# A change to a kernel

A Trainium2 kernel in raw Bass. Each change is traced through the code before it is run; then its result is given, and at the end why.

## The inputs

From the reference program:

~~~python
kernel_name = 'mk_decoder_postln_d1_seqx_r8_96b1c9'
~~~

The reference program's inputs, by name, type and shape:

~~~text
x: float32 [8, 128, 512]
ctx_1024: float32 [8, 128, 128]
mask_SxS2_ff0: float32 [128, 128]
L0_attn_attn_qkvw: float32 [512, 1536]
L0_attn_attn_qkvb: float32 [1536]
L0_attn_attn_ow: float32 [512, 512]
L0_attn_attn_ob: float32 [512]
L0_ffn_weight: float32 [512, 512]
L0_ffn_bias: float32 [512]
L0_ffn_gate_w: float32 [8, 512]
L0_ffn_in_channel_scale: float32 [8, 512]
L0_ffn_out_channel_scale: float32 [8, 512]
~~~

## The kernel

This version passes the check below. Parts that the changes do not touch are left out, as marked.

~~~python
from contextlib import ExitStack
import concourse.bass as bass
from concourse import mybir
F32 = mybir.dt.float32
F32R = mybir.dt.float32r
BF16 = mybir.dt.bfloat16
ALU = mybir.AluOpType
ACT = mybir.ActivationFunctionType
AX = mybir.AxisListType
P = 128
B = 8
GB = 2
NG = B // GB
TOK = GB * P
H = 512
KT = H // P
HEADS = 32
HD = H // HEADS
KVH = 8
HT = P // HD
E = 8
NPART = 3
SR = 6 * HD
SM = SR + NPART
VW = 32
NP = 2
NPB = 4
CONSTANTS = [("C", 0, "small")] + [("C", 0, "swt", k) for k in range(KT)]
EPS = 1e-5
LOWEST = -3.0e38
QBLK = 3 * H
def steps(table):
    out = []
    for token in table.split():
        name, _, index = token[2:].partition(":")
        out.append((token[0], int(token[1] == "'"), name, *(int(k) for k in index.split(",") if k)))
    return out
FIRST = steps("""
    C.w:0 A.xt:0 C.small A.xt:1 C.w:1 A.q:0 C.mask A.q:1 C.ow C.w:2 A.q:2 A.ldq A.q:3 A.v:1 A.lc A.v:0 C.swt:3 A.s:0,0
    A.s:0,1 C.swt:0 A.ldk A.s:0,2 A.s:0,3 A.s:0,4 A.s:0,5 A.s:0,6 A.s:0,7 A.s:1,0 A.s:1,1 A.s:1,2 A.s:1,3 A.s:1,4
    A.mt:0 A.s:1,5 A.s:1,6 A.s:1,7 C.swt:1 C.sign C.scales A.st:0,0 C.swt:2 A.st:0,1 A.st:0,2 C.rows A.pv:0,0 A.st:0,3
    A.pv:0,1 A.st:0,4 A.mt:1 A.pv:0,2 A.st:0,5 A.pv:0,3 A.st:0,6 A.pv:0,4 A.xb A.st:0,7 A.pv:0,5 A.st:1,0 A.pv:0,6
    A.st:1,1 A.pv:0,7 A.ot:0,0 A.st:1,2 A.ot:0,1 A.pv:1,0 A.st:1,3 A.pv:1,1 A.ct:0 A.st:1,4 A.pv:1,2 A.st:1,5 A.pv:1,3
    A.op:0 A.n1:0 A.st:1,6 A.pv:1,4 B.cp:0 A.st:1,7 A.pv:1,5 A.pv:1,6 A.pv:1,7 B.cp:1
""")
MIDDLE = steps("""
    A'ot:1,0 A.xt:0 A.xt:1 A'ot:1,1 B'ctx:0 B'ldc:0 B'ctx:1 B'xt:0 A'ct:1 A.q:0 A'op:1 A'n1:1 B'ldc:1 B'ldx:0 A.lc
    A.q:1 B'xt:1 A.q:2 A.ldq B'ldx:1 B's:0,0 B's:0,1 B's:0,2 A.q:3 B's:0,3 B's:0,4 B's:0,5 B's:0,6 B's:0,7 A.ldk A.v:0
    B's:1,0 B's:1,1 B's:1,2 B'mt:0 B's:1,3 B's:1,4 B's:1,5 A.v:1 B's:1,6 B'st:0,0 B's:1,7 B'st:0,1 A.s:0,0 B'st:0,2
    A.s:0,1 A.s:0,2 A.s:0,3 B'mt:1 A.s:0,4 A.xb B'st:0,3 A.s:0,5 B'st:0,4 B'pv:0,0 B'st:0,5 A.s:0,6 B'st:0,6 A.s:0,7
    A.s:1,0 A.s:1,1 B'st:0,7 A.s:1,2 A.s:1,3 B'st:1,0 B'pv:0,1 A.s:1,4 A.s:1,5 B'st:1,1 A.mt:0 B'st:1,2 A.s:1,6
    B'ot:0,0 B'st:1,3 B'ot:0,1 B'st:1,4 B'pv:1,0 B'st:1,5 A.s:1,7 B'st:1,6 B'n2:0 A.st:0,0 B'st:1,7 B'pv:1,1 A.mt:1
    B'ot:1,0 B'ot:1,1 A.st:0,1 A.st:0,2 B'n2:1 A.pv:0,0 A.st:0,3 B'cx:0 A.pv:0,1 A.st:0,4 A.pv:0,2 A.st:0,5 A.pv:0,3
    B'cx:1 A.st:0,6 A.pv:0,4 B'rl:1 B'rl:0 A.st:0,7 A.pv:0,5 B'rt:0 A.st:1,0 B'rt:1 A.pv:0,6 A.st:1,1 A.pv:0,7 B'rr:0
    A.st:1,2 A.pv:1,0 A.ot:0,0 A.ot:0,1 A.st:1,3 A.pv:1,1 A.st:1,4 A.pv:1,2 B'rr:1 A.ct:0 B.cp:0 A.st:1,5 A.pv:1,3
    B'is:1 B'is:0 A.st:1,6 A.op:0 B'os:0 A.pv:1,4 A.n1:0 B'os:1 B'ff:0 A.st:1,7 A.pv:1,5 B'ff:1 A.pv:1,6 A.pv:1,7
    B'n3:0 B.cp:1 B'n3:1
""")
LAST = steps("""
    A'ot:1,0 A'ot:1,1 B'ctx:0 B'xt:0 A'ct:1 B'ldx:0 A'op:1 A'n1:1 B'ldc:0 B'ctx:1 B'xt:1 B's:0,0 B'ldx:1 B's:0,1
    B's:0,2 B'ldc:1 B's:0,3 B's:0,4 B's:0,5 B's:0,6 B's:0,7 B's:1,0 B'mt:0 B's:1,1 B's:1,2 B's:1,3 B's:1,4 B's:1,5
    B's:1,6 B's:1,7 B'st:0,0 B'st:0,1 B'st:0,2 B'st:0,3 B'st:0,4 B'pv:0,0 B'mt:1 B'st:0,5 B'st:0,6 B'st:0,7 B'st:1,0
    B'pv:0,1 B'st:1,1 B'ot:0,0 B'st:1,2 B'st:1,3 B'ot:0,1 B'st:1,4 B'pv:1,0 B'n2:0 B'st:1,5 B'st:1,6 B'ot:1,0 B'st:1,7
    B'pv:1,1 B'ot:1,1 B'cx:0 B'rl:0 B'rt:0 B'cx:1 B'n2:1 B'rr:0 B'rl:1 B'rt:1 B'is:0 B'os:0 B'rr:1 B'is:1 B'ff:0
    B'os:1 B'ff:1 B'n3:0 B'n3:1
""")
TURNS = [(0, FIRST)] + [(t, MIDDLE) for t in range(1, NG)] + [(NG, LAST)]
NO_BANK = ("xb", "lc", "cp", "ldq", "ldk", "ldx", "ldc", "n1", "n2", "n3", "w", "ow", "mask", "sign", "rows", "scales")
class Ring:
    def __init__(self, threads, full, empty):
        self.full, self.empty = full, empty
        self.slot = {}
        self.count = {}
        places = {thread: [x[2:] for x in turn if x[0] == thread and x[2] not in NO_BANK + ("pv",)]
                  for thread, turn in (("A", MIDDLE), ("B", MIDDLE), ("C", CONSTANTS))}
        uses = [0] * 4
        for t, turn in TURNS:
            for thread, lag, *unit in turn:
                if thread not in threads or unit[0] in NO_BANK or thread == "A" and unit[0] == "pv" and unit[2] % 4:
                    continue
                unit = ("pv", unit[1], unit[2] // 4) if thread == "A" and unit[0] == "pv" else tuple(unit)
                if unit not in self.slot:
                    self.slot[unit] = (3 if unit[0] == "pv" else places[thread].index(unit) % 3, lag)
                k = self.slot[unit][0]
                self.count[unit, t] = uses[k]
                uses[k] += 1
    def before(self, i, unit):
        return self.count[unit, i + self.slot[unit][1]]
    def bank(self, *name):
        return self.slot[name][0]
    def wait_full(self, eng, i, *name):
        eng.wait_ge(self.full[self.bank(*name)], self.before(i, name) + 1)
    def wait_emptied(self, eng, i, *name):
        eng.wait_ge(self.empty[self.bank(*name)], self.before(i, name) + 1)
    def wait_free(self, eng, i, *name):
        n = self.before(i, name)
        if n > 0:
            eng.wait_ge(self.empty[self.bank(*name)], n)
    def is_full(self, *name):
        return self.full[self.bank(*name)], 1
    def is_empty(self, *name):
        return self.empty[self.bank(*name)], 1
def decoder_layer(nc, x, ctx_1024, mask, qkvw, qkvb, ow, ob, fw, fb, gate_w, in_cs, out_cs, out, scr_q, scr_k, scr_x, scr_c):
    es = ExitStack()
    with es:
        def sb(name, shape, dt):
            return es.enter_context(nc.sbuf_tensor(name, shape, dt))
        def sem(name):
            return es.enter_context(nc.semaphore(name))
# ... lines 110 to 127 left out
        pick = sb("pick", [4 * E, 2], F32)
        half = sb("half", [P, 2], F32)
        x_in = sb("x_in", [P, GB, H], F32)
        xb = sb("xb", [P, GB, H], F32)
# ... lines 132 to 135 left out
        qp = sb("qp", [P, NPART, KT, TOK], BF16)
        kp = sb("kp", [P, NPART, KT, TOK], BF16)
        wide_a = sb("wide_a", [P, 2, H], F32)
        va = sb("va", [P, GB, HEADS, VW], F32)
        pa = sb("pa", [P, NP, H], F32)
        nma = sb("nma", [P, GB, HEADS], F32)
        npa = sb("npa", [P, GB, NPART, HEADS], BF16)
        nra = sb("nra", [P, 2, HEADS], F32)
        mra = sb("mra", [NPART * HEADS, GB, P], BF16)
        cH = sb("cH", [P, KT, P], F32R)
        cL = sb("cL", [P, KT, P], F32R)
        rda = sb("rda", [P, HEADS], F32)
        x1 = sb("x1", [P, GB, H], F32)
        sta = sb("sta", [P, 6], F32)
        mva = sb("mva", [P, GB, 2], F32)
        rsa = sb("rsa", [P, GB, 2], F32)
        c_in = sb("c_in", [P, GB, P], F32)
        c_perm = sb("c_perm", [P, GB, P], F32)
        xp = sb("xp", [P, NPART, GB * KT * P], BF16)
        qx = sb("qx", [P, GB, HT, KT, P], BF16)
        kx = sb("kx", [P, GB, KVH, P], BF16)
        rc = sb("rc", [P, P], F32)
        cp = sb("cp", [P, GB, NPART, P], BF16)
        wide_b = sb("wide_b", [P, 2, H], F32)
        vx = sb("vx", [P, GB, KVH, VW], F32)
        pb = sb("pb", [P, NPB, H], F32)
        nmb = sb("nmb", [P, GB, HEADS], F32)
        npb = sb("npb", [P, GB, NPART, HEADS], BF16)
        nrb = sb("nrb", [P, 2, HEADS], F32)
        mrb = sb("mrb", [NPART * HEADS, GB, P], BF16)
        rdb = sb("rdb", [P, HEADS], F32)
        x2 = sb("x2", [P, GB, H], F32)
        stb = sb("stb", [P, 6], F32)
        mvb = sb("mvb", [P, GB, 2], F32)
        rsb = sb("rsb", [P, GB, 2], F32)
        lg = sb("lg", [E, TOK], F32)
        nl = sb("nl", [P, GB], F32)
        el = sb("el", [P, GB, E], F32)
        sl = sb("sl", [P, GB], F32)
        rl = sb("rl", [P, GB], F32)
        rt = sb("rt", [P, GB, E], F32)
        rtH = sb("rtH", [P, GB, E], F32R)
        rts = sb("rts", [P, GB, 4, E], F32)
        rT = sb("rT", [4 * E, TOK], F32R)
        def at(name, shape, dt, host, skip=0):
            return nc.alloc_sbuf_tensor_at(name, shape, dt, offset=nc.lookup_mloc(host).addr + skip)
        KB = 1024
        one_row = at("one_row", [NPART, TOK], BF16, cH)
        wraw = at("wraw", [P, KT, QBLK], F32, qs)
        oraw = at("oraw", [P, KT, H], F32, qx)
# ... lines 186 to 190 left out
        cslo = at("cslo", [4 * E, H], F32, wide_b, 2 * KB)
        graw = at("graw", [E, H], F32, x2)
        braw = at("braw", [2 * KT, P], F32, x2, 2 * KB)
        bperm = at("bperm", [2 * KT, P], F32, x2, 3 * KB)
        def per_seq(name, dt, quarter):
            return [at(f"{name}{b}", [P, KT, P], dt, qx, (8 * b + 2 * quarter) * KB) for b in range(GB)]
# ... lines 197 to 200 left out
        bank_a = [es.enter_context(nc.psum_tensor(f"bank_a{k}", [P, H], F32)) for k in range(4)]
        bank_b = [es.enter_context(nc.psum_tensor(f"bank_b{k}", [P, H], F32)) for k in range(4)]
        ra = Ring("A", [sem(f"full_a{k}") for k in range(4)], [sem(f"empty_a{k}") for k in range(4)])
        rb = Ring("BC", [sem(f"full_b{k}") for k in range(4)], [sem(f"empty_b{k}") for k in range(4)])
        def pa_bank(*name):
            return bank_a[ra.bank(*name)]
        def pb_bank(*name):
            return bank_b[rb.bank(*name)]
# ... lines 209 to 221 left out
        ln_a, rstd_step_a, rstd_a, x1_made = sem("ln_a"), sem("rstd_step_a"), sem("rstd_a"), sem("x1_made")
        def seq_sems(*names):
            return [[sem(f"{n}{b}") for b in range(GB)] for n in names]
# ... lines 225 to 230 left out
        ln_b, rstd_step_b, rstd_b, x2_made, x2_biased = seq_sems("ln_b", "rstd_step_b", "rstd_b", "x2_made", "x2_biased")
        top_made, route_step, route_made = seq_sems("top_made", "route_step", "route_made")
        zh_made, zl_made, y_made, out_stored = seq_sems("zh_made", "zl_made", "y_made", "out_stored")
        def permuted(ap):
            return ap.rearrange("p (h d) -> p d h", d=HD)
        def by_head(ap):
            return ap.rearrange("p (m h d) -> p m h d", m=KT, d=HD)
        def tile_permuted(ap):
            return ap.rearrange("p (m d h) -> p m h d", m=KT, d=HD)
        def tokens(b):
            return slice(b * P, (b + 1) * P)
        def w_views(dst, src, kt, blk):
            to, of = dst[:, kt, blk * H:(blk + 1) * H], src[:, kt, blk * H:(blk + 1) * H]
            if blk == 2:
                return to, of
            return to.rearrange("p (m d h) -> p m d h", m=KT, d=HD), of.rearrange("p (m h d) -> p m d h", m=KT, d=HD)
        block = es.enter_context(nc.Block())
        @block.sync
        def _(sp):
            def load_x(i):
                sp.dma_start(x_in[:], x[GB * i:GB * (i + 1)].rearrange("b p f -> p b f")).then_inc(x_loaded, 16)
            def load_c(i):
                sp.dma_start(c_in[:], ctx_1024[GB * i:GB * (i + 1)].rearrange("b p f -> p b f")).then_inc(c_loaded, 16)
            def stack(dst, scratch, lows_first, done):
                n = 2 if lows_first else 0
                for row, first, last in ((0, 0, NPART), (3, n // 2, n // 2 + 2), (5, n, n + 1)):
                    src = scratch[first * HD:last * HD]
                    sp.dma_start(dst[row * HD:(row + last - first) * HD], src).then_inc(done, 16)
            wv = qkvw.rearrange("(kt p) n -> p kt n", p=P)
            sp.dma_start(wraw[:, :, 0:H], wv[:, :, 0:H]).then_inc(ld_w[0], 16)
# ... lines 261 to 265 left out
            sp.dma_start(oraw[:], ow.rearrange("(kt p) n -> p kt n", p=P)).then_inc(ld_ow, 16)
            sp.dma_start(fraw[:], fw.rearrange("(ot p) n -> p ot n", p=P)).then_inc(ld_fw, 16)
            sp.dma_start(obias[:], ob.partition_broadcast(P)).then_inc(ld_ob, 16)
            sp.dma_start(mraw[:], mask).then_inc(ld_mask, 16)
# ... lines 270 to 273 left out
            for t, turn in TURNS:
                for thread, lag, *step in turn:
# ... lines 276 to 319 left out
                    elif name == "mt":
# ... lines 321 to 323 left out
                        for c in range(NPART):
                            row = dst[SR + c:SR + c + 1, :, :, tokens(b)] if thread == "A" else dst[SR + c:SR + c + 1, b]
                            sp.dma_start(row.rearrange("r h m t -> r (h m) t"),
                                         src[c * HEADS:(c + 1) * HEADS, b, :]).then_inc(done, 16)
                    elif thread == "A" and name == "lc":
                        if i > 0:
# ... lines 330 to 343 left out
                    elif thread == "B" and name == "n3":
                        b = step[1]
                        sp.wait_ge(y_made[b], i + 1)
                        sp.dma_start(out[GB * i + b], x2[:, b, :]).then_inc(out_stored[b], 16)
            for b in range(GB):
                sp.wait_ge(out_stored[b], 16 * NG)
        @block.gpsimd
        def _(pool):
            pool.memset(idf[:], 0.0).then_inc(ident_step, 1)
            pool.wait_ge(ident_step, 1)
            pool.affine_select(out=idf[:], in_=idf[:], compare_op=ALU.not_equal, fill=1.0, base=0,
                               pattern=[[-1, P]], channel_multiplier=1).then_inc(idents, 1)
            pool.memset(half[:], -0.5).then_inc(picks, 1)
            pool.memset(va[:], 1.0).then_inc(ones_a, 1)
            pool.memset(pick[:, 0:1], 0.0).then_inc(picks, 1)
# ... lines 359 to 363 left out
            pool.memset(one_row[:], 1.0).then_inc(ones_row, 1)
            pool.wait_ge(idents, 1)
            pool.tensor_copy(idb[:], idf[:]).then_inc(idents, 1)
            def split_max(i, b, base, ring, nm, np_, nr, steps_done, parts_done):
                ring.wait_emptied(pool, i, "s", b, HT - 1)
                pool.tensor_copy(np_[:, b, 0, :], nm[:, b, :]).then_inc(steps_done, 1)
                pool.wait_ge(steps_done, base + 1)
                pool.tensor_tensor(nr[:, 0, :], nm[:, b, :], np_[:, b, 0, :], ALU.subtract).then_inc(steps_done, 1)
                pool.wait_ge(steps_done, base + 2)
                pool.tensor_copy(np_[:, b, 1, :], nr[:, 0, :]).then_inc(steps_done, 1)
                pool.wait_ge(steps_done, base + 3)
                pool.tensor_tensor(np_[:, b, 2, :], nr[:, 0, :], np_[:, b, 1, :], ALU.subtract).then_inc(parts_done, 1)
            def rstd(n, mv, rs, stats, step_done, done):
                pool.wait_ge(stats, 3 * n + 3)
                pool.tensor_scalar(rs[:, 0:1], mv[:, 1:2], EPS, None, ALU.add).then_inc(step_done, 1)
                pool.wait_ge(step_done, n + 1)
                pool.tensor_tensor(rs[:, 1:2], rs[:, 0:1], half[:, 0:1], ALU.pow).then_inc(done, 1)
            for t, turn in TURNS:
                for thread, lag, *step in turn:
                    i = t - lag
                    name = step[0]
                    if thread == "A" and name == "xb":
                        pool.wait_ge(x_loaded, 16 * (i + 1))
                        if i == 0:
                            pool.wait_ge(ld_ob, 16)
                        else:
                            ra.wait_emptied(pool, i - 1, "op", 1)
                        for b in range(GB):
                            pool.tensor_tensor(xb[:, b, :], x_in[:, b, :], obias[:], ALU.add).then_inc(xb_made, 1)
                    elif thread == "A" and name == "q":
                        j = step[1]
                        part, slot = (qp[:, 0], j) if j < 2 else (kp[:, 2], j - 2)
                        pool.wait_ge(a_second, 4 * i + j + 1)
                        mid = (qp if j < 2 else kp)[:, 1, 2 * slot:2 * slot + 2, :]
                        pool.tensor_tensor(part[:, 2 * slot:2 * slot + 2, :], wide_a[:, j % 2].rearrange("p (m t) -> p m t", m=2),
                                           mid, ALU.subtract).then_inc(a_third, 1)
                    elif thread == "A" and name == "mt":
                        split_max(i, step[1], 3 * (GB * i + step[1]), ra, nma, npa, nra, max_split_a, max_parts_a)
                    elif thread == "A" and name == "op":
                        rstd(GB * i + step[1], mva[:, step[1]], rsa[:, step[1]], ln_a, rstd_step_a, rstd_a)
                    elif thread == "B" and name == "xt":
                        b = step[1]
                        pool.wait_ge(b_second[b], i + 1)
                        own = slice(b * H, (b + 1) * H)
                        pool.tensor_tensor(xp[:, 0, own], wide_b[:, b], xp[:, 1, own], ALU.subtract).then_inc(b_third[b], 1)
                    elif thread == "B" and name == "ctx":
                        b = step[1]
                        pool.wait_ge(c_second[b], i + 1)
                        pool.tensor_tensor(cp[:, b, 2, :], rc[:], cp[:, b, 1, :], ALU.subtract).then_inc(c_third[b], 1)
                    elif thread == "B" and name == "cp":
                        b = step[1]
# ... lines 415 to 428 left out
                    elif thread == "B" and name == "cx":
                        b = step[1]
                        rb.wait_full(pool, i, *step)
                        if i == 0 and b == 0:
                            pool.wait_ge(ld_fb, 16)
                        pool.tensor_tensor(x2[:, b, :], x2[:, b, :], fbias[:], ALU.add).then_inc(x2_biased[b], 1)
                    elif thread == "B" and name == "is":
                        b = step[1]
                        pool.wait_ge(zh_made[b], i + 1)
                        pool.tensor_tensor(zL[b][:], zf[b][:], zH[b][:].bitcast(F32), ALU.subtract).then_inc(zl_made[b], 1)
                    elif thread == "B" and name == "ff":
                        b = step[1]
                        rstd(2 * i + 1, mvb[:, b], rsb[:, b], ln_b[b], rstd_step_b[b], rstd_b[b])
                    elif thread == "C" and name == "ow":
                        pool.wait_ge(ow_high, KT)
                        for kt in range(KT):
                            pool.tensor_tensor(owL[:, kt, :], oraw[:, kt, :], owH[:, kt, :].bitcast(F32), ALU.subtract).then_inc(ow_low, 1)
        @block.scalar
        def _(act):
            act.dma_start(x_in[:], x[0:GB].rearrange("b p f -> p b f")).then_inc(x_loaded, 16)
            for t, turn in TURNS:
                for thread, lag, *step in turn:
# ... lines 451 to 468 left out
                    elif name == "st":
                        b, j = step[1:]
                        n = (GB * i + b) * HT + j
                        if thread == "A":
                            ra.wait_full(act, i, *step)
                            if n >= NP:
                                act.wait_ge(pv_a, n - NP + 1)
                            act.activation(pa[:, n % NP, :], pa_bank(*step)[:], ACT.Exp, scale=HD ** -0.5).then_inc(*ra.is_empty(*step))
                        else:
                            rb.wait_full(act, i, *step)
                            if n >= NPB:
                                act.wait_ge(pv_b, n // NPB)
                            if n == 0:
                                act.wait_ge(scales, 2)
                            act.activation(pb[:, n % NPB, :], pb_bank(*step)[:], ACT.Exp).then_inc(*rb.is_empty(*step))
                    elif thread == "A" and name == "pv" and step[2] % 4 == 3:
                        b, u = step[1], step[2] // 4
                        act.wait_ge(pv_a, (GB * i + b) * HT + 4 * u + 4)
                        act.activation(wide_a[:, u, :], pa_bank("pv", b, u)[:], ACT.Copy).then_inc(*ra.is_empty("pv", b, u))
                    elif thread == "B" and name == "pv":
                        b, u = step[1:]
                        act.wait_ge(pv_b, 2 * (GB * i + b) + u + 1)
                        act.activation(wide_b[:, u, :], pb_bank(*step)[:], ACT.Copy).then_inc(*rb.is_empty(*step))
                    elif thread == "A" and name == "ct":
                        ra.wait_full(act, i, *step)
                        if i == 0 and step[1] == 0:
                            act.wait_ge(rows_a, 16)
                            act.wait_ge(rows_b, 16 * GB)
                        act.activation(cH[:], pa_bank(*step)[:].rearrange("p (k t) -> p k t", k=KT), ACT.Copy).then_inc(ch_made, 1)
                    elif thread == "B" and name == "xt":
                        b = step[1]
                        rb.wait_full(act, i, *step)
                        if i > 0:
                            act.wait_ge(x_stored[b], 16 * i)
                        act.activation(xp[:, 2, b * H:(b + 1) * H], pb_bank(*step)[:], ACT.Copy, scale=HD ** -0.5).then_inc(b_first[b], 1)
                    elif thread == "B" and name == "ctx":
                        b = step[1]
                        rb.wait_full(act, i, *step)
                        if i > 0:
                            act.wait_ge(c_stored[b], 16 * i)
                        act.activation(cp[:, b, 0, :], pb_bank(*step)[:, 0:P], ACT.Copy).then_inc(c_first[b], 1)
                    elif thread == "B" and name == "cx":
                        b = step[1]
                        rb.wait_full(act, i, *step)
                        act.activation(x2T[b][:], pb_bank(*step)[:].rearrange("p (k t) -> p k t", k=KT), ACT.Copy).then_inc(*rb.is_empty(*step))
                    elif thread == "B" and name == "rl":
                        rb.wait_full(act, i, *step)
                        act.activation(lg[:, tokens(step[1])], pb_bank(*step)[0:E, 0:P], ACT.Copy).then_inc(*rb.is_empty(*step))
                    elif thread == "B" and name == "rt":
                        b = step[1]
                        act.wait_ge(top_made[b], i + 1)
                        act.activation(el[:, b, :], pb_bank(*step)[:, 0:E], ACT.Exp, bias=nl[:, b:b + 1]).then_inc(*rb.is_empty(*step))
                    elif thread == "B" and name == "rr":
                        rb.wait_full(act, i, *step)
# ... lines 523 to 527 left out
                    elif thread == "B" and name == "os":
                        b = step[1]
                        rb.wait_full(act, i, *step)
                        rb.wait_emptied(act, i, "is", b)
                        act.activation(x2T[b][:], pb_bank(*step)[:].rearrange("p (k t) -> p k t", k=KT), ACT.Copy).then_inc(*rb.is_empty(*step))
                    elif thread == "C" and name == "w":
# ... lines 534 to 537 left out
                    elif thread == "C" and name == "ow":
                        act.wait_ge(ld_ow, 16)
                        for kt in range(KT):
                            act.activation(owH[:, kt, :], oraw[:, kt, :], ACT.Copy).then_inc(ow_high, 1)
                    elif thread == "C" and name == "sign":
                        act.wait_ge(ld_fw, 16)
                        for k in range(KT):
                            act.activation(sgn[:, k, :], fraw[:, k, :], ACT.Sign).then_inc(signs, 1)
        @block.vector
        def _(dve):
            def deviations(n, v, b):
                dve.wait_ge(ln_b[b], 3 * n + 1)
                dve.bn_stats(stb[:], v).then_inc(ln_b[b], 1)
                dve.wait_ge(ln_b[b], 3 * n + 2)
                dve.bn_aggr(mvb[:, b], stb[:]).then_inc(ln_b[b], 1)
            def normalise(n, v, b, done):
                dve.wait_ge(rstd_b[b], n + 1)
                dve.tensor_scalar(v, v, mvb[:, b, 0:1], rsb[:, b, 1:2], ALU.subtract, ALU.mult).then_inc(done, 1)
            for t, turn in TURNS:
                for thread, lag, *step in turn:
                    i = t - lag
                    name = step[0]
                    if thread == "A" and name == "xt":
                        u = step[1]
                        dve.wait_ge(xh_made, 2 * i + u + 1)
                        dve.tensor_tensor(xL[:, 2 * u:2 * u + 2, :], pa_bank(*step)[:].rearrange("p (m t) -> p m t", m=2),
                                          xH[:, 2 * u:2 * u + 2, :].bitcast(F32), ALU.subtract).then_inc(*ra.is_empty(*step))
                    elif thread == "A" and name == "q":
                        j = step[1]
                        parts, slot, hi = (qp, j, 2) if j < 2 else (kp, j - 2, 0)
                        dve.wait_ge(a_first, 4 * i + j + 1)
                        if 4 * i + j >= 2:
                            dve.wait_ge(a_third, 4 * i + j - 1)
                        for m in range(2):
                            last = dve.scalar_tensor_tensor(wide_a[:, j % 2, m * TOK:(m + 1) * TOK], pa_bank(*step)[:, m * TOK:(m + 1) * TOK],
                                                            bqk[:, 2 * j + m:2 * j + m + 1], parts[:, hi, 2 * slot + m, :], ALU.add, ALU.subtract)
                        last.then_inc(*ra.is_empty(*step))
                        ra.wait_emptied(dve, i, *step)
# ... lines 576 to 590 left out
                    elif name == "mt":
# ... lines 592 to 594 left out
                        dve.tensor_copy(mr[:, b, :], bank(*step)[0:NPART * HEADS, 0:P // 2].bitcast(BF16)).then_inc(*ring.is_empty(*step))
                    elif thread == "A" and name == "ot":
                        b, u = step[1:]
                        ra.wait_full(dve, i, *step)
# ... lines 599 to 601 left out
                        dve.wait_ge(recip_a, 2 * (GB * i + b) + u + 1)
                        dve.tensor_tensor(x1[:, b, :].rearrange("p (c u s d) -> p u s c d", c=KT, u=2, d=HD)[:, u], v[:, :, :, 0:HD],
                                          rd.broadcast_to([P, 4, 4, HD]), ALU.mult).then_inc(*ra.is_empty(*step))
                    elif thread == "A" and name == "ct":
                        dve.wait_ge(ch_made, GB * i + step[1] + 1)
                        dve.tensor_tensor(cL[:], pa_bank(*step)[:].rearrange("p (k t) -> p k t", k=KT), cH[:].bitcast(F32),
                                          ALU.subtract).then_inc(*ra.is_empty(*step))
                    elif thread == "A" and name == "op":
                        b = step[1]
                        n = GB * i + b
                        ra.wait_full(dve, i, *step)
                        dve.wait_ge(xb_made, n + 1)
                        dve.tensor_tensor(tile_permuted(x1[:, b, :]), by_head(pa_bank(*step)[:]), by_head(xb[:, b, :]), ALU.add).then_inc(*ra.is_empty(*step))
                        ra.wait_emptied(dve, i, *step)
                        dve.bn_stats(sta[:], x1[:, b, :]).then_inc(ln_a, 1)
                        dve.wait_ge(ln_a, 3 * n + 1)
                        dve.bn_aggr(mva[:, b], sta[:]).then_inc(ln_a, 2)
                    elif thread == "A" and name == "n1":
                        b = step[1]
                        dve.wait_ge(rstd_a, GB * i + b + 1)
                        dve.tensor_scalar(x1[:, b, :], x1[:, b, :], mva[:, b, 0:1], rsa[:, b, 1:2], ALU.subtract, ALU.mult).then_inc(x1_made, 1)
                    elif thread == "B" and name == "xt":
                        b = step[1]
                        dve.wait_ge(b_first[b], i + 1)
                        own = slice(b * H, (b + 1) * H)
                        rest = wide_b[:, b]
                        dve.scalar_tensor_tensor(rest, pb_bank(*step)[:], HD ** -0.5, xp[:, 2, own], ALU.mult, ALU.subtract).then_inc(*rb.is_empty(*step))
                        rb.wait_emptied(dve, i, *step)
                        dve.tensor_copy(xp[:, 1, own], rest).then_inc(b_second[b], 1)
                    elif thread == "B" and name == "ctx":
                        b = step[1]
                        dve.wait_ge(c_first[b], i + 1)
                        if b == 1:
                            dve.wait_ge(c_third[0], i + 1)
                        elif i > 0:
                            dve.wait_ge(c_third[1], i)
                        dve.tensor_tensor(rc[:], pb_bank(*step)[:, 0:P], cp[:, b, 0, :], ALU.subtract).then_inc(*rb.is_empty(*step))
                        rb.wait_emptied(dve, i, *step)
                        dve.tensor_copy(cp[:, b, 1, :], rc[:]).then_inc(c_second[b], 1)
                    elif thread == "B" and name == "s":
# ... lines 642 to 647 left out
                        for r in range(4):
                            col = (4 * (g % 2) + r) * KT + g // 2
                            last = dve.tensor_tensor_reduce(x2[:, b, r * P:(r + 1) * P], pb_bank(*step)[:, r * P:(r + 1) * P], mraw[:], -1.0, -LOWEST,
                                                            ALU.add, ALU.min, nmb[:, b, col:col + 1])
                        last.then_inc(*rb.is_empty(*step))
                    elif thread == "B" and name == "ot":
                        b, u = step[1:]
                        rb.wait_full(dve, i, *step)
                        v = pb_bank(*step)[:].rearrange("p (r c w) -> p r c w", r=4, w=VW)
                        rd = rdb[:, 16 * u:16 * u + 16].rearrange("p (r c o) -> p r c o", r=4, o=1)
                        dve.reciprocal(rd, v[:, :, :, HD:HD + 1]).then_inc(recip_b[b], 1)
                        dve.wait_ge(recip_b[b], 2 * i + u + 1)
                        dve.tensor_tensor(x2[:, b, :].rearrange("p (u c r d) -> p u r c d", u=2, c=4, d=HD)[:, u], v[:, :, :, 0:HD],
                                          rd.broadcast_to([P, 4, 4, HD]), ALU.mult).then_inc(*rb.is_empty(*step))
                        if u == 1:
                            rb.wait_emptied(dve, i, "ot", b, 0)
                            rb.wait_emptied(dve, i, "ot", b, 1)
                            dve.tensor_tensor(by_head(x2[:, b, :]), by_head(x2[:, b, :]), tile_permuted(x1[:, b, :]), ALU.add).then_inc(ln_b[b], 1)
                            deviations(2 * i, x2[:, b, :], b)
                    elif thread == "B" and name == "n2":
                        b = step[1]
                        normalise(2 * i, x2[:, b, :], b, x2_made[b])
                    elif thread == "B" and name == "rt":
                        b = step[1]
                        rb.wait_full(dve, i, *step)
                        dve.tensor_reduce(nl[:, b:b + 1], pb_bank(*step)[:, 0:E], AX.X, ALU.max, negate=True).then_inc(top_made[b], 1)
                    elif thread == "B" and name == "rr":
                        b = step[1]
                        rb.wait_emptied(dve, i, "rt", b)
                        dve.tensor_reduce(sl[:, b:b + 1], el[:, b, :], AX.X, ALU.add).then_inc(route_step[b], 1)
                        dve.wait_ge(route_step[b], 5 * i + 1)
                        dve.reciprocal(rl[:, b:b + 1], sl[:, b:b + 1]).then_inc(route_step[b], 1)
                        dve.wait_ge(route_step[b], 5 * i + 2)
                        dve.tensor_scalar(rt[:, b, :], el[:, b, :], rl[:, b:b + 1], None, ALU.mult).then_inc(route_step[b], 1)
                        dve.wait_ge(route_step[b], 5 * i + 3)
                        dve.tensor_copy(rtH[:, b, :], rt[:, b, :]).then_inc(route_step[b], 1)
                        dve.wait_ge(route_step[b], 5 * i + 4)
                        high = rtH[:, b, :].bitcast(F32)
                        for k in (0, 2):
                            dve.tensor_copy(rts[:, b, k, :], high)
                            last = dve.tensor_tensor(rts[:, b, k + 1, :], rt[:, b, :], high, ALU.subtract)
                            last.then_inc((route_step if k == 0 else route_made)[b], 1)
                    elif thread == "B" and name == "is":
                        b = step[1]
                        rb.wait_full(dve, i, *step)
                        rb.wait_emptied(dve, i, "cx", b)
                        dve.tensor_tensor(zf[b][:], pb_bank(*step)[:].rearrange("p (k t) -> p k t", k=KT), x2T[b][:], ALU.mult).then_inc(*rb.is_empty(*step))
                    elif thread == "B" and name == "ff":
                        b = step[1]
                        rb.wait_full(dve, i, *step)
                        rb.wait_emptied(dve, i, "os", b)
                        scaled = x2T[b][:].rearrange("p k t -> p (k t)")
                        dve.tensor_tensor(scaled, pb_bank(*step)[:], scaled, ALU.mult).then_inc(*rb.is_empty(*step))
                        rb.wait_emptied(dve, i, *step)
                        dve.wait_ge(x2_biased[b], i + 1)
                        dve.tensor_tensor(x2[:, b, :], scaled, x2[:, b, :], ALU.add).then_inc(ln_b[b], 1)
                        deviations(2 * i + 1, x2[:, b, :], b)
                    elif thread == "B" and name == "n3":
                        b = step[1]
                        normalise(2 * i + 1, x2[:, b, :], b, y_made[b])
                    elif thread == "C" and name == "w":
                        blk = step[1]
                        for kt in range(KT):
                            dve.wait_ge(w_high, KT * blk + kt + 1)
                            low, raw = w_views(wL, wraw, kt, blk)
                            high = wH[:, kt, blk * H:(blk + 1) * H].bitcast(F32)
                            if blk < 2:
                                high = high.rearrange("p (m d h) -> p m d h", m=KT, d=HD)
                            dve.tensor_tensor(low, raw, high, ALU.subtract).then_inc(w_low, 1)
                    elif thread == "C" and name == "small":
                        dve.wait_ge(ld_small, 32)
                        dve.tensor_copy(bperm[:].rearrange("p (d h) -> p d h", d=HD), permuted(braw[:])).then_inc(bias_permuted, 1)
                        rb.wait_full(dve, 0, "small")
                        dve.tensor_copy(bqk[:], pb_bank("small")[:, 0:2 * KT])
                        dve.tensor_copy(gT[:], pb_bank("small")[:, P:P + KT * E].rearrange("p (k e) -> p k e", e=E)).then_inc(*rb.is_empty("small"))
                    elif thread == "C" and name == "mask":
                        dve.wait_ge(ld_mask, 16)
                        dve.tensor_copy(mH[:], mraw[:]).then_inc(masks, 1)
                        dve.wait_ge(masks, 1)
                        dve.tensor_tensor(mL[:], mraw[:], mH[:].bitcast(F32), ALU.subtract).then_inc(masks, 1)
                        dve.wait_ge(idents, 1)
                        dve.tensor_copy(idr[:], idf[:]).then_inc(masks, 1)
# ... lines 730 to 732 left out
                    elif thread == "C" and name == "scales":
                        dve.wait_ge(ld_cs, 16 * 8)
                        dve.wait_ge(picks, 5)
                        for k, (raw, dst) in enumerate(((icr, icS), (ocr, ocS))):
                            dve.tensor_copy(cshi[:], raw[:]).then_inc(scale_step, 1)
                            dve.wait_ge(scale_step, 3 * k + 1)
                            dve.tensor_tensor(cslo[:], raw[:], cshi[:].bitcast(F32), ALU.subtract).then_inc(scale_step, 1)
                            dve.wait_ge(scale_step, 3 * k + 2)
                            dve.tensor_scalar(cslo[:], cslo[:], pick[:, 1:2], None, ALU.mult).then_inc(scale_step, 1)
                            dve.wait_ge(scale_step, 3 * k + 3)
                            dve.scalar_tensor_tensor(dst[:], cshi[:].bitcast(F32), pick[:, 0:1], cslo[:], ALU.mult, ALU.add).then_inc(scales, 1)
                            dve.wait_ge(scales, k + 1)
        @block.tensor
        def _(pe):
            def project(dst, lefts, rights):
                for kt in range(KT):
                    (lh, ll), (rh, rl_) = lefts(kt), rights(kt)
                    pe.matmul(dst, lh, rh, start=kt == 0, stop=False)
                    pe.matmul(dst, lh, rl_, start=False, stop=False)
                    last = pe.matmul(dst, ll, rh, start=False, stop=kt == KT - 1)
                return last
            for t, turn in TURNS:
                for thread, lag, *step in turn:
# ... lines 756 to 800 left out
                    elif name == "mt":
                        b = step[1]
                        ring, parts, done = (ra, npa, max_parts_a) if thread == "A" else (rb, npb, max_parts_b[b])
                        if i == 0:
                            pe.wait_ge(idents, 2)
                        pe.wait_ge(done, GB * i + b + 1 if thread == "A" else i + 1)
                        pe.transpose(dst[0:NPART * HEADS, 0:P // 2].bitcast(BF16), parts[:, b].rearrange("p c h -> p (c h)"), idb[:]).then_inc(*ring.is_full(*step))
                    elif thread == "A" and name == "st":
# ... lines 809 to 816 left out
                    elif thread == "A" and name == "pv":
                        b, j = step[1:]
                        n = (GB * i + b) * HT + j
                        if j % 4 == 0:
                            ra.wait_free(pe, i, "pv", b, j // 4)
                        dst = pa_bank("pv", b, j // 4)
                        ra.wait_emptied(pe, i, "st", b, j)
# ... lines 824 to 829 left out
                    elif name == "ot":
                        b, u = step[1:]
                        ring, wide = (ra, wide_a) if thread == "A" else (rb, wide_b)
                        ring.wait_emptied(pe, i, "pv", b, u)
                        for s in range(4):
                            last = pe.transpose(dst[:, s * P:(s + 1) * P], wide[:, u, s * P:(s + 1) * P], idf[:])
                        last.then_inc(*ring.is_full(*step))
                    elif thread == "A" and name == "ct":
                        b = step[1]
                        ra.wait_emptied(pe, i, "ot", b, 0)
                        ra.wait_emptied(pe, i, "ot", b, 1)
                        for kt in range(KT):
                            last = pe.transpose(dst[:, kt * P:(kt + 1) * P], x1[:, b, kt * P:(kt + 1) * P], idf[:])
# ... lines 843 to 850 left out
                    elif thread == "B" and name == "xt":
                        b = step[1]
                        pe.wait_ge(x1_made, GB * i + b + 1)
                        for kt in range(KT):
                            last = pe.transpose(dst[:, kt * P:(kt + 1) * P], x1[:, b, kt * P:(kt + 1) * P], idf[:])
# ... lines 856 to 890 left out
                    elif thread == "B" and name == "cx":
                        b = step[1]
                        pe.wait_ge(x2_made[b], i + 1)
                        for kt in range(KT):
                            last = pe.transpose(dst[:, kt * P:(kt + 1) * P], x2[:, b, kt * P:(kt + 1) * P], idf[:])
                        last.then_inc(*rb.is_full(*step))
                    elif thread == "B" and name == "rl":
                        b = step[1]
                        rb.wait_emptied(pe, i, "cx", b)
                        for kt in range(KT):
                            last = pe.matmul(dst[0:E, 0:P], gT[:, kt, :], x2T[b][:, kt, :], start=kt == 0, stop=kt == KT - 1)
                        last.then_inc(*rb.is_full(*step))
                    elif thread == "B" and name == "rt":
                        b = step[1]
                        rb.wait_emptied(pe, i, "rl", b)
                        pe.transpose(dst[:, 0:E], lg[:, tokens(b)], idf[0:E, 0:E]).then_inc(*rb.is_full(*step))
                    elif thread == "B" and name == "rr":
# ... lines 908 to 910 left out
                    elif thread == "B" and name == "is":
                        b = step[1]
                        rb.wait_emptied(pe, i, "rr", b)
                        for kt in range(KT):
                            last = pe.matmul(dst[:, kt * P:(kt + 1) * P], icS[:, kt * P:(kt + 1) * P], rT[:, tokens(b)], start=True, stop=True)
# ... lines 916 to 944 left out
_INS = ["x", "ctx_1024", "mask_SxS2_ff0", "L0_attn_attn_qkvw", "L0_attn_attn_qkvb", "L0_attn_attn_ow", "L0_attn_attn_ob",
        "L0_ffn_weight", "L0_ffn_bias", "L0_ffn_gate_w", "L0_ffn_in_channel_scale", "L0_ffn_out_channel_scale"]
def kernel(**inputs):
# ... lines 948 to 953 left out
    for name in _INS:
        a = _np.ascontiguousarray(inputs[name])
        arrays[f"in_{name}_dram"] = a
        args.append(nc.dram_tensor(f"in_{name}_dram", a.shape, _mybir.dt.from_np(a.dtype), kind="ExternalInput").ap())
    args.append(nc.dram_tensor("out_0_dram", (B, P, H), F32, kind="ExternalOutput").ap())
    for name, shape in (("scr_q", (NG, NPART * HD, HT, KT * TOK)), ("scr_k", (NG, NPART * HD, HT, KT * TOK)),
                        ("scr_x", (NG, GB, NPART * HD, HT, KT * P)), ("scr_c", (NG, GB, NPART * HD, KVH, P))):
        args.append(nc.dram_tensor(name, shape, BF16, kind="Internal").ap())
# ... lines 962 to 965 left out
~~~

## The check

Each version is built for the chip and then run in the instruction-level simulator with its race detector on. The run must end, and the outputs must be finite and agree with the reference within bounds. A version can fail by a data race, a semaphore race, a deadlock, NaN or inf, wrong values, a read of memory that it has not written, or a refusal by the build. The simulator fills memory that was never written with NaN and refuses most reads of bytes that still belong to an earlier tile.

## Change 1, to the kernel above

~~~diff
--- before.py
+++ after.py
@@ -61,7 +61,7 @@
     B's:0,2 B'ldc:1 B's:0,3 B's:0,4 B's:0,5 B's:0,6 B's:0,7 B's:1,0 B'mt:0 B's:1,1 B's:1,2 B's:1,3 B's:1,4 B's:1,5
     B's:1,6 B's:1,7 B'st:0,0 B'st:0,1 B'st:0,2 B'st:0,3 B'st:0,4 B'pv:0,0 B'mt:1 B'st:0,5 B'st:0,6 B'st:0,7 B'st:1,0
     B'pv:0,1 B'st:1,1 B'ot:0,0 B'st:1,2 B'st:1,3 B'ot:0,1 B'st:1,4 B'pv:1,0 B'n2:0 B'st:1,5 B'st:1,6 B'ot:1,0 B'st:1,7
-    B'pv:1,1 B'ot:1,1 B'cx:0 B'rl:0 B'rt:0 B'cx:1 B'n2:1 B'rr:0 B'rl:1 B'rt:1 B'is:0 B'os:0 B'rr:1 B'is:1 B'ff:0
+    B'pv:1,1 B'ot:1,1 B'cx:0 B'rl:0 B'rt:0 B'n2:1 B'cx:1 B'rr:0 B'rl:1 B'rt:1 B'is:0 B'os:0 B'rr:1 B'is:1 B'ff:0
     B'os:1 B'ff:1 B'n3:0 B'n3:1
 """)
 TURNS = [(0, FIRST)] + [(t, MIDDLE) for t in range(1, NG)] + [(NG, LAST)]
@@ -148,7 +148,7 @@
         x1 = sb("x1", [P, GB, H], F32)
         sta = sb("sta", [P, 6], F32)
         mva = sb("mva", [P, GB, 2], F32)
-        rsa = sb("rsa", [P, GB, 2], F32)
+        rsa = sb("rsa", [P, GB, 3], F32)
         c_in = sb("c_in", [P, GB, P], F32)
         c_perm = sb("c_perm", [P, GB, P], F32)
         xp = sb("xp", [P, NPART, GB * KT * P], BF16)
@@ -167,7 +167,7 @@
         x2 = sb("x2", [P, GB, H], F32)
         stb = sb("stb", [P, 6], F32)
         mvb = sb("mvb", [P, GB, 2], F32)
-        rsb = sb("rsb", [P, GB, 2], F32)
+        rsb = sb("rsb", [P, GB, 3], F32)
         lg = sb("lg", [E, TOK], F32)
         nl = sb("nl", [P, GB], F32)
         el = sb("el", [P, GB, E], F32)
@@ -376,8 +376,10 @@
             def rstd(n, mv, rs, stats, step_done, done):
                 pool.wait_ge(stats, 3 * n + 3)
                 pool.tensor_scalar(rs[:, 0:1], mv[:, 1:2], EPS, None, ALU.add).then_inc(step_done, 1)
-                pool.wait_ge(step_done, n + 1)
-                pool.tensor_tensor(rs[:, 1:2], rs[:, 0:1], half[:, 0:1], ALU.pow).then_inc(done, 1)
+                pool.wait_ge(step_done, 2 * n + 1)
+                pool.tensor_tensor(rs[:, 1:2], rs[:, 0:1], half[:, 0:1], ALU.pow).then_inc(step_done, 1)
+                pool.wait_ge(step_done, 2 * n + 2)
+                pool.tensor_scalar(rs[:, 2:3], mv[:, 0:1], rs[:, 1:2], -1.0, ALU.mult, ALU.mult).then_inc(done, 1)
             for t, turn in TURNS:
                 for thread, lag, *step in turn:
                     i = t - lag
@@ -489,6 +491,15 @@
                         b, u = step[1:]
                         act.wait_ge(pv_b, 2 * (GB * i + b) + u + 1)
                         act.activation(wide_b[:, u, :], pb_bank(*step)[:], ACT.Copy).then_inc(*rb.is_empty(*step))
+                    elif thread == "A" and name == "n1":
+                        b = step[1]
+                        act.wait_ge(rstd_a, GB * i + b + 1)
+                        act.activation(x1[:, b, :], x1[:, b, :], ACT.Identity, bias=rsa[:, b, 2:3], scale=rsa[:, b, 1:2]).then_inc(x1_made, 1)
+                    elif thread == "B" and name in ("n2", "n3"):
+                        b = step[1]
+                        act.wait_ge(rstd_b[b], 2 * i + (1 if name == "n2" else 2))
+                        act.activation(x2[:, b, :], x2[:, b, :], ACT.Identity, bias=rsb[:, b, 2:3],
+                                       scale=rsb[:, b, 1:2]).then_inc((x2_made if name == "n2" else y_made)[b], 1)
                     elif thread == "A" and name == "ct":
                         ra.wait_full(act, i, *step)
                         if i == 0 and step[1] == 0:
@@ -550,9 +561,6 @@
                 dve.bn_stats(stb[:], v).then_inc(ln_b[b], 1)
                 dve.wait_ge(ln_b[b], 3 * n + 2)
                 dve.bn_aggr(mvb[:, b], stb[:]).then_inc(ln_b[b], 1)
-            def normalise(n, v, b, done):
-                dve.wait_ge(rstd_b[b], n + 1)
-                dve.tensor_scalar(v, v, mvb[:, b, 0:1], rsb[:, b, 1:2], ALU.subtract, ALU.mult).then_inc(done, 1)
             for t, turn in TURNS:
                 for thread, lag, *step in turn:
                     i = t - lag
@@ -616,10 +624,6 @@
                         dve.bn_stats(sta[:], x1[:, b, :]).then_inc(ln_a, 1)
                         dve.wait_ge(ln_a, 3 * n + 1)
                         dve.bn_aggr(mva[:, b], sta[:]).then_inc(ln_a, 2)
-                    elif thread == "A" and name == "n1":
-                        b = step[1]
-                        dve.wait_ge(rstd_a, GB * i + b + 1)
-                        dve.tensor_scalar(x1[:, b, :], x1[:, b, :], mva[:, b, 0:1], rsa[:, b, 1:2], ALU.subtract, ALU.mult).then_inc(x1_made, 1)
                     elif thread == "B" and name == "xt":
                         b = step[1]
                         dve.wait_ge(b_first[b], i + 1)
@@ -664,9 +668,6 @@
                             rb.wait_emptied(dve, i, "ot", b, 1)
                             dve.tensor_tensor(by_head(x2[:, b, :]), by_head(x2[:, b, :]), tile_permuted(x1[:, b, :]), ALU.add).then_inc(ln_b[b], 1)
                             deviations(2 * i, x2[:, b, :], b)
-                    elif thread == "B" and name == "n2":
-                        b = step[1]
-                        normalise(2 * i, x2[:, b, :], b, x2_made[b])
                     elif thread == "B" and name == "rt":
                         b = step[1]
                         rb.wait_full(dve, i, *step)
@@ -702,9 +703,6 @@
                         dve.wait_ge(x2_biased[b], i + 1)
                         dve.tensor_tensor(x2[:, b, :], scaled, x2[:, b, :], ALU.add).then_inc(ln_b[b], 1)
                         deviations(2 * i + 1, x2[:, b, :], b)
-                    elif thread == "B" and name == "n3":
-                        b = step[1]
-                        normalise(2 * i + 1, x2[:, b, :], b, y_made[b])
                     elif thread == "C" and name == "w":
                         blk = step[1]
                         for kt in range(KT):
~~~

### Trace

1. The diff, in order.
 - LAST: `B'n2:1` moves ahead of `B'cx:1`.
 - `rsa`, `rsb`: last dimension grows from 2 to 3, 16 to 24 bytes a partition each.
 - `rstd` (pool): waits on `step_done` become `2n+1` and `2n+2`. The pow now increments `step_done`. A third op reads `mv[:, 0:1]` and `rs[:, 1:2]`, writes `rs[:, 2:3]` and increments `done`.
 - ACT: new branches `n1`, `n2`/`n3`, in place on `x1`/`x2`, incrementing `x1_made`, `x2_made`, `y_made`.
 - DVE: `normalise` and its three branches go.

2. Bank order after the LAST swap. `n2` is in `NO_BANK`, so `Ring` never counts it; slots come from MIDDLE and counts from bank units alone. `cx:1` still follows `rt:0` and precedes `rr:0`, so no count moves.

3. `rstd` counting. For `rstd_step_a`, call n = `GB*i + b` runs 0..7. Call 0 waits at 1 and 2, call 1 at 3 and 4, call 7 at 15 and 16; each call adds two. For `rstd_step_b[b]`, n = `2*i` and `2*i+1` gives the same pattern. The printed `ff` uses `2 * i + 1`; the `2 * i` call is not printed (partly left out). `done` still rises by one a call, so `rstd_a >= GB*i+b+1` and `rstd_b[b] >= 2*i+1` or `2*i+2` fit. Only pool increments and waits on the step semaphores, each wait at the full count so far.

4. Operand legality. The new pool op takes a `[P,1]` F32 SBUF scalar and an immediate, no PSUM. Its inputs were written by the pow, awaited at `2n+2`, and by `bn_aggr`, awaited at `3n+3`. The ACT op uses bias and scale as `[P,1]` operands, which the Trainium skill's ScalarE page allows: func(scale*in + bias). Identity is listed among the engine's functions. The arithmetic is x*r + (-mean*r), equal to (x-mean)*r up to fp32 rounding.

5. Does `n1` on ACT start after x1 is complete? DVE `op` writes x1, waits emptied, runs `bn_stats` (+1), waits `3n+1`, then `bn_aggr` (+2). Pool waits `3n+3`, then `rstd_a`. For n=0: 1, 3, then rstd_a 1, ACT proceeds. The stats read is finished by then as well. Closed.

6. Readers of x1 that formerly relied on DVE order. PE `xt` waits `x1_made >= GB*i+b+1`. DVE `B ot` with u=1 reads `x1[:, b, :]` with no wait on `x1_made`. Could it read unnormalised data? DVE's earlier `xt` waits `b_first[b]`, set by ACT after `rb.wait_full` on PE's transposes, which followed `x1_made`. Thus ordered. The next overwrite, `A.ot`, comes after `xt` and `B'ot` of the previous batch in DVE order: MIDDLE has `B'ot:0,1` well before `A.ot:0,0`, and `x1[1]` waits for the turn after.

7. x2. `ot` with u=1 adds (ln_b +1), stats, aggr; pool waits `3n+3`; ACT `n2` waits `rstd_b[b] >= 2*i+1`. Then `x2_made` goes to PE `cx`; pool's `fbias` add waits `rb.wait_full` on `cx`; DVE `ff` waits `x2_biased`; ACT `n3` waits `2*i+2`; SP stores after `y_made`. Every link is a semaphore. The following write to `x2[:, b]` is DVE `B s` scratch output in the next turn; its guard would be in lines 642 to 647, left out. Printed evidence: the store's read needs that guard whichever engine made y, and a wait on `out_stored` covers ACT through `y_made`. Nothing printed shows a gap.

8. Reuse of the small buffers. Does pool overwrite `rsa[:, b]` while ACT reads it? The next `rstd` for b waits on ln_a from DVE `op` a turn later, after DVE `xt:b`, which is after `x1_made`. For `rsb[:, b]` between n=2i and 2i+1: `ff` on DVE follows PE `cx`, which waited `x2_made`, so ACT `n2` has finished. Between 2i+1 and 2i+2: ACT's `pv` copies of the next turn follow `n3` in a strict FIFO queue, PE `ot` waits for them, and DVE `ot` for PE. The same chains put DVE's next `bn_aggr` into `mva`/`mvb` after pool's new mean read.

9. DVE waits that left with the removed branches. `sta` from `op:0` to `op:1`: DVE `xt:0` lies between and covers `aggr`. From `op:1` to the next `op:0`, `xt:1` lies between. For `stb`, `ot:0,1` and then `ot:1,1` lose the `n2:0` wait. Can `bn_stats` for b=1 overwrite `stb` under `bn_aggr` of b=0? It is a write after a read on one DVE queue; the VectorE page's stale-data warning concerns reads after writes, so it does not settle this. Several DVE ops stand between (the reciprocal, the multiply and emptied waits), and those wait on their own completions after the aggr. Closed.

10. Deadlock: ACT now blocks at n1, n2, n3. PE `cx` waits on `x2_made`, and ACT `cx` waits on PE, so on ACT n2:b must precede cx:b. MIDDLE: `n2:0`, `n2:1`, `cx:0`, `cx:1`. LAST after the swap: `n2:0` ... `cx:0` ... `n2:1`, `cx:1`. With the former order ACT would have stuck on `cx:1`; the swap cures it. `n1:0` precedes `xt:0` a turn later; `n1:1` precedes `xt:1` in MIDDLE and LAST. `n3` follows `ff` throughout.

11. Forward dependencies: ACT `st` of A waits for pv n-2, sometimes listed later. MIDDLE: `A.st:0,2` needs `pv:0,0`, and `n2:1` stands between. PE has no n2 step; its `pv:0,0` needs `st:0,0` emptied and bank 3 free, both from earlier ACT work. So PE advances, `st:0,2` runs, then n2:1. FIRST: `n1:0` sits before `st:1,6`, which needs `pv:1,4`; n1:0 needs only `op:0`, listed earlier, and `pv:1,3` precedes both. MIDDLE: `st:1,6` needs `pv:1,4`; PE passes `op:0` and `os:0` first, neither needing n1:0, which ACT reaches afterwards. For B, `st:0,4`, `st:1,0` and `st:1,4` need the adjacent pv, with no n between. At the tail, `A.pv:1,7` precedes n3:0; no cycle.

12. Weighing. No printed fault remains. The riskiest new access is DVE's unguarded read of x1 in `B ot`, closed by the earlier `dve.wait_ge(b_first[b], i + 1)`; the riskiest schedule point, ACT `cx:1`, is closed by the LAST swap. Residual doubt lies in left-out lines. The forecast is a pass.

Verdict before the run: it passes the check (chance of passing: 87 in 100).

### Result

The version passed the check. It also gave the right result on a Trainium2 chip.

## Why change 1 passed

A near version deadlocked:

~~~text
DeadlockException: Deadlock detected!
simulate(): machine quiescent with 29 timeline(s) still parked — deadlock:
  core 0 I-1547: parked on SemWait { wait: SyncWait { sync_type: semaphore, id: 109, ant_name: Some("full_b1"), wait_mode: sem_ge_imm, wait_value: Some(75), wait_reg: None }, receive_overhead_ns: 8 }
  core 0 I-2816: parked on SemWait { wait: SyncWait { sync_type: semaphore, id: 110, ant_name: Some("full_b2"), wait_mode: sem_ge_imm, wait_value: Some(71), wait_reg: None }, receive_overhead_ns: 7 }
[cut]
~~~

From that version to this one:

~~~diff
--- before.py
+++ after.py
@@ -62,5 +62,5 @@
     B's:1,6 B's:1,7 B'st:0,0 B'st:0,1 B'st:0,2 B'st:0,3 B'st:0,4 B'pv:0,0 B'mt:1 B'st:0,5 B'st:0,6 B'st:0,7 B'st:1,0
     B'pv:0,1 B'st:1,1 B'ot:0,0 B'st:1,2 B'st:1,3 B'ot:0,1 B'st:1,4 B'pv:1,0 B'n2:0 B'st:1,5 B'st:1,6 B'ot:1,0 B'st:1,7
-    B'pv:1,1 B'ot:1,1 B'cx:0 B'rl:0 B'rt:0 B'cx:1 B'n2:1 B'rr:0 B'rl:1 B'rt:1 B'is:0 B'os:0 B'rr:1 B'is:1 B'ff:0
+    B'pv:1,1 B'ot:1,1 B'cx:0 B'rl:0 B'rt:0 B'n2:1 B'cx:1 B'rr:0 B'rl:1 B'rt:1 B'is:0 B'os:0 B'rr:1 B'is:1 B'ff:0
     B'os:1 B'ff:1 B'n3:0 B'n3:1
 """)
~~~

The change moves `n1`, `n2` and `n3` from the DVE to ACT, so these steps now take a place in ACT's program order. The place that could most easily break is `cx` for b=1 in LAST. PE's `cx` begins with `pe.wait_ge(x2_made[b], i + 1)`, and `x2_made` is now incremented by ACT's `n2`. ACT's own `cx` begins with `rb.wait_full(act, i, *step)`, which needs PE's `cx`. ACT runs its list in order, so `n2:1` must stand before `cx:1`. The swapped line `B'n2:1 B'cx:1` provides that; MIDDLE already has `B'n2:0` and `B'n2:1` before both `cx` steps.

The near version differs only in that line, with `B'cx:1 B'n2:1`. There ACT waits for `cx:1` to be full, PE waits for `x2_made[1]`, and the increment stands behind ACT's own wait. The message shows instructions parked on `full_b1` and `full_b2`, which fits ring B banks that PE never fills. By `Ring`'s counts, `full_b1` at 75 is `cx:1` of LAST, which ACT and the pool engine both await, and `full_b2` at 71 is `rt:1` of LAST, which the DVE awaits and PE lists after `cx:1`. The old order was harmless while the DVE, which has no wait on `cx:1` before `n2:1`, did the normalising. The rule comes from the code: an in-order engine must issue an increment before its own wait that depends on it.

The trace in hindsight. The forecast was right. Step 10 decided it: it named the old order, `cx:1` ahead of `n2:1`, as the place where ACT would have stuck, and the near run agrees.

Step 9 holds, though its last point rests on the order of the one DVE queue: the waits it counts are on `recip_b[b]` and the ring's empty semaphores, raised by the later DVE ops themselves, and none names the increment of `bn_aggr`.

Step 7 rested on left-out lines for the guard of `B s`, and step 3 for the `2 * i` call. The pass settles these doubts for the simulator, and the right result on the chip agrees.

To carry over. When a step moves to another in-order engine, check in every turn table that its increment stands before any wait on that engine which depends on it, the last turn included.
